# A change to a kernel

A Trainium2 kernel in raw Bass. Each change is traced through the code before it is run; then its result is given, and at the end why.

## The inputs

From the reference program:

~~~python
kernel_name = 'mk_xattn_ffn_d2_seqx_r8_e258b0'
~~~

The reference program's inputs, by name, type and shape:

~~~text
x: float32 [4, 256, 256]
ctx_1024: float32 [4, 256, 128]
fside_BxS2xS2_0: float32 [4, 256, 256]
L0_xattn_Wq: float32 [128, 128]
L0_xattn_bq: float32 [128]
L0_xattn_Wk: float32 [128, 128]
L0_xattn_bk: float32 [128]
L0_ffn_w_fc: float32 [1024, 256]
L0_ffn_w_proj: float32 [256, 1024]
L1_ffn_Wq: float32 [256, 512]
L1_ffn_keys: float32 [4, 128, 2, 64]
L1_ffn_e_down: float32 [2048, 256]
L1_ffn_e_up: float32 [2048, 256]
~~~

## The kernel

This version passes the check below. Parts that the changes do not touch are left out, as marked.

~~~python
from contextlib import ExitStack
import concourse.bass as bass
import numpy as np
from concourse import mybir
ALU = mybir.AluOpType
ACT = mybir.ActivationFunctionType
F32 = mybir.dt.float32
F32R = mybir.dt.float32r
BF16 = mybir.dt.bfloat16
U32 = mybir.dt.uint32
AX = mybir.AxisListType
P = 128
MAGIC = 12582912.0
LN_EPS = 1e-5
SQ_EPS = 1e-6
SQ_MAX = 127.0
# ... lines 17 to 24 left out
def build(nc, x, ctx_1024, fside, wq0, bq0, wk0, bk0, w_fc, w_proj, wq1, keys, e_down, e_up, out):
    B, S, D = x.shape
    C = ctx_1024.shape[2]
    HID = w_fc.shape[0]
    H, NK, _, DK = keys.shape
    E = e_down.shape[0]
    K = 8
    NT = B * S // P
    TPB = S // P
    EROWS = E // NK
    NS = len(SHRINKS)
    CH = 1024
    NBLK = CH // TB_BLOCK
    NCH = 2 * HID * D // P // CH
    NU = NCH * NS
    ctx = ExitStack()
    with ctx:
        def sb(name, shape, dt=F32):
            return ctx.enter_context(nc.sbuf_tensor(name, shape, dt))
        def sem(name):
            return ctx.enter_context(nc.semaphore(name))
        X = sb("X", [P, NT, D])
        CTX = sb("CTX", [P, NT, C])
        GUW = sb("GUW", [P, NT, D])
        ctxT = sb("ctxT", [P, B * S])
        XN = sb("XN", [P, NT, D])
# ... lines 51 to 56 left out
        ident = sb("ident", [P, P])
        identb = sb("identb", [P, P], BF16)
        nidentr = sb("nidentr", [P, P], F32R)
        ones = sb("ones", [P, P])
        magic_bf = sb("magic_bf", [P, 1])
        nmagic = sb("nmagic", [P, 1])
# ... lines 63 to 72 left out
        ARENA = 33 * 1024
        arena = sb("arena", [P, ARENA])
        def cut(at, n, dt=F32):
            v = arena[:, at:at + n]
            return v if dt == F32 else v.bitcast(dt)
        KI = 1024
        W = cut(0, 4 * KI)
        W1T = cut(4 * KI, 2 * KI).rearrange("p (k o) -> p k o", k=2)
        W2T = cut(6 * KI, 2 * KI).rearrange("p (k o) -> p k o", k=HID // P)
        h2T = cut(8 * KI, 8 * KI).rearrange("p (k t) -> p k t", k=HID // P)
# ... lines 83 to 91 left out
        KY = cut(28 * KI, 512).rearrange("p (h c) -> p h c", h=H)
# ... lines 93 to 95 left out
        errm = cut(30 * KI + 512, NBLK * NS).rearrange("p (b j) -> p b j", b=NBLK)
        qs = cut(30 * KI + 768, 10 * NBLK).rearrange("p (s b) -> p s b", s=10)
# ... lines 98 to 117 stand in the diff
        iotaI = cut(13 * KI, 2 * KI, BF16).rearrange("p (j g) -> p j g", g=32)
        oh = cut(15 * KI, 2 * KI, BF16).rearrange("p (j g) -> p j g", g=32)
        msk = cut(17 * KI, 1 * KI, BF16).rearrange("p (j g) -> p j g", g=32)
        wc = cut(18 * KI, 3 * KI, BF16).rearrange("p (c j g) -> p c j g", c=3, g=32)
        xT4 = cut(21 * KI, 1 * KI).rearrange("p (s k t) -> p s k t", s=2, k=2)
        qT4 = cut(22 * KI, 2 * KI).rearrange("p (s h t) -> p s h t", s=2, h=H)
# ... lines 124 to 128 left out
        m_xs = sb("m_xs", [P, B, 2])
        sm = sb("sm", [P, B, 2, 2])
        tmpa = sb("tmpa", [P, B, 2])
        tmpb = sb("tmpb", [P, B, 2])
        rsc = sb("rsc", [P, B, 4])
        rin = sb("rin", [P, B, 4])
        m_a = sb("m_a", [P, B])
        sm2 = sb("sm2", [P, B, 2])
        t2a = sb("t2a", [P, B])
        t2b = sb("t2b", [P, B])
        rsc2 = sb("rsc2", [P, B, 4])
# ... lines 140 to 146 left out
        fin = sb("fin", [P, H, K])
        pk = sb("pk", [P, H, K], U32)
        pab = sb("pab", [P, 2, H, K], U32)
        pabf = sb("pabf", [P, 2, H, K])
        isel = sb("isel", [P, 2, H, K])
        hi = sb("hi", [P, H, K])
# ... lines 153 to 159 stand in the diff
            return bank[i][:, :].rearrange("p (a n) -> p a n", a=2)
        ld = {n: sem("ld_" + n) for n in ("x", "ctx", "guw", "w0", "b0", "wfc", "wproj", "wq1", "keys", "ed", "eu")}
        s_const = sem("s_const")
# ... lines 163 to 177 stand in the diff
        def _(sp):
            sp.dma_start(CTX[:, :, :], ctx_1024.rearrange("b (n p) c -> p (b n) c", p=P)).then_inc(ld["ctx"], 16)
# ... lines 180 to 183 left out
            sp.dma_start(X[:, :, :], x.rearrange("b (n p) d -> p (b n) d", p=P)).then_inc(ld["x"], 16)
# ... lines 185 to 187 left out
            sp.dma_start(GUW[:, :, :], fside.rearrange("b (n p) d -> p (b n) d", p=P)).then_inc(ld["guw"], 16)
# ... lines 189 to 201 left out
        def _(pool):
            n = [0]
            def link(ins):
                n[0] += 1
                ins.then_inc(s_pool, 1)
                pool.wait_ge(s_pool, n[0])
# ... lines 208 to 225 left out
            def square_hidden(i):
                m, half = i // 2, i % 2
                pool.wait_ge(s["f1_e"], i + 1)
                pool.tensor_tensor(h2T[:, m, half * 512:half * 512 + 512], hr[:, i % 2, :], hr[:, i % 2, :],
                                   ALU.mult).then_inc(s["hsq"], 1)
# ... lines 231 to 235 left out
            for g in range(NU):
                pool.wait_ge(s["squared"], g + 1)
# ... lines 238 to 240 left out
                pool.tensor_tensor(qf[:, g % 2], sq[:, :, 0:32], sq[:, :, 32:64], ALU.add).then_inc(s["folded"], 1)
                if g % NS == 8 and g // NS + 1 < NCH:
                    split(g // NS + 1)
                if 27 <= g < 35:
# ... lines 245 to 255 stand in the diff
                for k in range(2):
                    for n in range(2):
                        last = pe.transpose(dst[:, k, n * P:n * P + P], src[:, n, k * P:k * P + P], idn)
                return last
            pe.wait_ge(s_const, 1)
# ... lines 261 to 375 left out
                if 41 <= g < 49:
                    ffn1(g - 33)
# ... lines 378 to 453 stand in the diff
                    if i:
                        pe.wait_ge(s["d_q_e"], 2 * b + 1)
# ... lines 456 to 460 left out
                    last.then_inc(s["d_q_t"], 1)
            def sims(b, n):
                t = 2 * b + n
                pe.wait_ge(s["d_q_e"], 2 * b + 2)
                if t:
                    pe.wait_ge(s["d_simread"], t)
# ... lines 467 to 471 left out
                last.then_inc(s["d_sim_t"], 1)
            def experts(b, lo, hi_):
                for i in range(lo, hi_):
                    g = 8 * b + i
                    if g >= 2:
                        pe.wait_ge(s["d_g_e"], g - 1)
                    for r in range(2):
                        for k in range(2):
                            at = (2 * i + r) * P
                            last = pe.matmul(bk2(4 + i % 2)[:, r, :], EDT[:, k, at:at + P], xT4[:, b % 2, k, :],
                                             start=(k == 0), stop=(k == 1))
                    last.then_inc(s["d_g_t"], 1)
# ... lines 484 to 489 stand in the diff
                        pe.wait_ge(s["d_c_e"], u - 1)
                    for g8 in range(8):
                        g = 8 * q + g8
                        for c in range(3):
# ... lines 494 to 526 stand in the diff
            for i in range(2):
                act.wait_ge(s["ctxT_t"], i + 1)
                act.copy(ctxT[:, i * 512:i * 512 + 512], bank[1 + i][:, :]).then_inc(s["ctxT_e"], 1)
            act.wait_ge(s["w0T_t"], 1)
            act.copy(W0[:, 2:4, :], bank[0][:, 0:2 * P].rearrange("p (w c) -> p w c", w=2)).then_inc(s["w0T_e"], 1)
            act.wait_ge(s["keyT_t"], 1)
            act.copy(keysT[:, :, :], bank[3].rearrange("p (h c) -> p h c", h=H)).then_inc(s["keyT_e"], 1)
            act.wait_ge(ld["b0"], 32)
            for w in range(2):
                for half in range(2):
                    act.wait_ge(s["qk_t"], 2 * w + half + 1)
                    act.activation(qkT[:, w, half * 512:half * 512 + 512], bank[2 * w + half], ACT.Identity,
                                   bias=(bq, bk)[w][:, 0:1]).then_inc(s["qk_e"], 1)
            def std(b, n, name):
                act.wait_ge(s[name + "_var"], b + 1)
                act.activation(rstd[:, n * b:n * b + n], mv[:, n * b:n * b + n, 1], ACT.Sqrt,
                               bias=lneps[:, 0:1]).then_inc(s[name + "_std"], 1)
# ... lines 544 to 590 left out
            for g in range(NU):
# ... lines 592 to 614 left out
                if 26 <= g < 34:
                    relu(g - 26)
# ... lines 617 to 659 stand in the diff
                for i in range(2):
                    act.wait_ge(s["d_q_t"], 2 * b + i + 1)
                    act.copy(qT4[:, b % 2, 2 * i:2 * i + 2, :], bk2(6)).then_inc(s["d_q_e"], 1)
            def gate(b, lo, hi_):
                for i in range(lo, hi_):
                    g = 8 * b + i
                    act.wait_ge(s["d_g_t"], g + 1)
# ... lines 667 to 678 stand in the diff
            def link(ins):
                n[0] += 1
                ins.then_inc(s_dve, 1)
                dve.wait_ge(s_dve, n[0])
            def ln_stats(b, nt, name):
                for t in range(nt * b, nt * b + nt):
                    ins = dve.bn_stats(stats[:, t, :], X[:, t, :])
                link(ins)
                for t in range(nt * b, nt * b + nt):
                    ins = dve.bn_aggr(mv[:, t, :], stats[:, t, :])
                ins.then_inc(s[name + "_var"], 1)
            def ln_apply(b, nt, name):
                if nt == NT:
                    dve.wait_ge(s[name + "_std"], 1)
                else:
                    dve.wait_ge(s[name + "_std"], b + 1)
                link(dve.reciprocal(rstd[:, nt * b:nt * b + nt], rstd[:, nt * b:nt * b + nt]))
                for t in range(nt * b, nt * b + nt):
                    ins = dve.tensor_scalar(XN[:, t, :], X[:, t, :], mv[:, t, 0:1], rstd[:, t:t + 1],
                                            ALU.subtract, ALU.mult)
                    if nt == NT and t % 2:
                        ins.then_inc(s[name], 1)
                if nt != NT:
                    ins.then_inc(s[name], 1)
# ... lines 703 to 764 left out
            for g in range(NU):
# ... lines 766 to 781 left out
                if g == 9:
                    for b in range(B):
                        dve.wait_ge(s["attn_t"], b + 1)
                        xb = X[:, 2 * b:2 * b + 2, :]
# ... lines 786 to 789 left out
                if g == 12:
# ... lines 791 to 795 left out
                    for b in range(B):
                        ln_apply(b, 2, "ln2")
# ... lines 798 to 800 left out
                    quantise(g // NS - 1)
# ... lines 802 to 906 stand in the diff
                        ins = dve.max(s12[:, h, a, :], bank[a][:, h * NK:h * NK + NK])
                link(ins)
                for h in range(H):
# ... lines 910 to 915 stand in the diff
                for h in range(H):
                    ins = dve.max(fin[:, h, :], flat[:, h, :])
                link(ins)
                for h in range(H):
                    ins = dve.max_index(pk[:, h, :], fin[:, h, :], flat[:, h, :])
                dve.tensor_scalar(coef[:, :, :], fin[:, :, :], 0.0, None, ALU.max)
# ... lines 922 to 927 stand in the diff
                i8 = iota8[:, 0, :].unsqueeze(1).to_broadcast([P, H * K, K])
                for a in range(2):
                    e3 = eqs.rearrange("p h k j -> p (h k) j")
                    sel = pabf[:, a].rearrange("p h k -> p (h k)").unsqueeze(2).to_broadcast([P, H * K, K])
                    link(dve.tensor_tensor(e3, i8, sel, ALU.is_equal))
# ... lines 933 to 935 left out
                pv = pack[:, :, :].rearrange("p f (h k) -> p f h k", h=H)
                link(dve.tensor_scalar(hi[:, :, :], isel[:, 0], float(EROWS), float(NK - 1), ALU.is_ge, ALU.mult))
                dve.tensor_tensor(pv[:, 1], isel[:, 1], hi[:, :, :], ALU.max)
                dve.tensor_scalar(pv[:, 0], isel[:, 0], float(EROWS - 1), slot16[:, 0:1], ALU.min, ALU.add)
                link(dve.tensor_copy(pv[:, 2], coef[:, :, :]))
# ... lines 941 to 953 stand in the diff
                ins.then_inc(s["d_onehot"], 1)
            def weigh(t):
                b, i = t // 2, t % 2
                dve.wait_ge(s["d_g_e"], 8 * b + 8)
                if t >= 2:
                    dve.wait_ge(s["d_up_t"], t - 1)
                gv = G[:, b % 2, :, i * P:i * P + P].rearrange("p e (s g) -> p g s e", s=4)
                pv = PR[:, i, :, :].rearrange("p e (s g) -> p g s e", s=4)
                for q in range(4):
                    dve.wait_ge(s["d_c_t"], 4 * t + q + 1)
                    cv = bank[2 + q % 2][:, :].rearrange("p (g s e) -> p g s e", g=8, s=4)
                    dve.tensor_tensor(pv[:, 8 * q:8 * q + 8], cv, gv[:, 8 * q:8 * q + 8], ALU.mult
                                      ).then_inc(s["d_c_e"], 1)
            def result(t):
                dve.wait_ge(s["d_up_t"], t + 1)
# ... lines 969 to 979 stand in the diff
def kernel(**inputs):
# ... lines 981 to 994 left out
~~~

## The check

Each version is built for the chip and then run in the instruction-level simulator with its race detector on. The run must end, and the outputs must be finite and agree with the reference within bounds. A version can fail by a data race, a semaphore race, a deadlock, NaN or inf, wrong values, a read of memory that it has not written, or a refusal by the build. The simulator fills memory that was never written with NaN and refuses most reads of bytes that still belong to an earlier tile.

## Change 1, to the kernel above

~~~diff
--- before.py
+++ after.py
@@ -98,20 +98,23 @@
         qkT = cut(8 * KI, 2 * KI).rearrange("p (w t) -> p w t", w=2)
         att = cut(10 * KI, 2 * KI).rearrange("p (n m) -> p n m", n=NT)
         attT = cut(12 * KI, 2 * KI).rearrange("p (n m) -> p n m", n=NT)
-        xs = cut(0, 2 * KI).rearrange("p (n d) -> p n d", n=NT)
-        ws = cut(2 * KI, 2 * KI).rearrange("p (n d) -> p n d", n=NT)
-        xwq = cut(4 * KI, 2 * KI, BF16).rearrange("p (b w n d) -> p b w n d", b=B, w=2, n=2)
-        xwT = cut(6 * KI, 2 * KI, BF16).rearrange("p (b w k t) -> p b w k t", b=B, w=2, k=2)
-        hh = cut(8 * KI, 2 * KI).rearrange("p (n o) -> p n o", n=NT)
-        wsb = cut(10 * KI, 1 * KI).rearrange("p (b o) -> p b o", b=B)
-        sg = cut(11 * KI, 1 * KI).rearrange("p (n i) -> p n i", n=NT)
-        av = cut(12 * KI, 1 * KI).rearrange("p (n i) -> p n i", n=NT)
-        a2 = cut(13 * KI, 2 * KI).rearrange("p (b w n i) -> p b w n i", b=B, w=2, n=2)
-        a2q = cut(15 * KI, 1 * KI, BF16).rearrange("p (b w n i) -> p b w n i", b=B, w=2, n=2)
-        a2T = cut(16 * KI, 1 * KI, BF16).rearrange("p (b w t) -> p b w t", b=B, w=2)
-        dg = cut(18 * KI, 2 * KI).rearrange("p (b k r c) -> p b k r c", b=B, k=2, r=2)
-        dw = cut(20 * KI, 1 * KI).rearrange("p (b k c) -> p b k c", b=B, k=2)
-        yy = cut(22 * KI, 2 * KI).rearrange("p (n o) -> p n o", n=NT)
+        def cset(at, n, dt=F32):
+            return arena[:, 25 * KI:33 * KI].rearrange("p (s n) -> p s n", s=2)[:, :, at:at + n] if dt == F32 else \
+                arena[:, 25 * KI:33 * KI].bitcast(dt).rearrange("p (s n) -> p s n", s=2)[:, :, 2 * at:2 * at + 2 * n]
+        xs = cset(0, 512).rearrange("p s (n d) -> p s n d", n=2)
+        ws = cset(512, 512).rearrange("p s (n d) -> p s n d", n=2)
+        hh = xs
+        yy = ws
+        xwq = cset(1024, 512, BF16).rearrange("p s (w n d) -> p s w n d", w=2, n=2)
+        a2 = cset(1024, 512).rearrange("p s (w n i) -> p s w n i", w=2, n=2)
+        xwT = cset(1536, 512, BF16).rearrange("p s (w k t) -> p s w k t", w=2, k=2)
+        wsb = cset(2048, 256)
+        sg = cset(2304, 256).rearrange("p s (n i) -> p s n i", n=2)
+        av = cset(2560, 256).rearrange("p s (n i) -> p s n i", n=2)
+        a2q = cset(2816, 256, BF16).rearrange("p s (w n i) -> p s w n i", w=2, n=2)
+        a2T = cset(3072, 256, BF16).rearrange("p s (w t) -> p s w t", w=2)
+        dg = cset(3328, 512).rearrange("p s (k r c) -> p s k r c", k=2, r=2)
+        dw = cset(3840, 256).rearrange("p s (k c) -> p s k c", k=2)
         G = cut(0, 8 * KI).rearrange("p (s e t) -> p s e t", s=2, e=EROWS)
         PR = cut(8 * KI, 4 * KI).rearrange("p (s e t) -> p s e t", s=2, e=EROWS)
         iotaJ = cut(12 * KI, 1 * KI, BF16).rearrange("p (j g) -> p j g", g=32)
@@ -153,7 +156,7 @@
         coef = sb("coef", [P, H, K])
         cres = sb("cres", [P, H, K])
         pack = sb("pack", [P, 5, H * K], BF16)
-        packT = sb("packT", [P, 5, H * K], BF16)
+        packT = ctxT[:, 0:5 * H * K].bitcast(BF16).rearrange("p (s f k) -> p s f k", s=2, f=5)
         pair = [ctx.enter_context(nc.psum_tensor(f"pair{i}", [P, 1024], F32)) for i in range(4)]
         bank = [pair[i // 2][:, i % 2 * 512:i % 2 * 512 + 512] for i in range(8)]
         def bk2(i):
@@ -163,15 +166,19 @@
         s_pool = sem("s_pool")
         s_dve = sem("s_dve")
         s_act = sem("s_act")
+        F2_BANK = (4, 5, 7, 3)
         names = """w0T_t w0T_e ctxT_t ctxT_e keyT_t keyT_e qk_t qk_e energy_t negmax probs_exp probs xT_t xT_e
             attT_t attT_e attn_t x1 ln1_var ln1_std ln1 guwT_t guwT_e ln2_var ln2_std ln2 x2T_t x2T_e edT_t edT_e
             scaled absolute part1 part2 y_act y_dve clipped diff squared folded reduced wquant wT_t wT_e f1_t f1_e hsq f2_t x2
-            ln3_var ln3_std ln3 c_xT_t c_ratio c_root c_diag c_bc_t c_pre c_quant c_qT_t c_qT_e c_h_t c_wsb c_h
-            c_silu c_a c_aT_t c_ratio2 c_root2 c_diag2 c_bc2_t c_pre2 c_quant2 c_q2T_t c_q2T_e c_y_t c_wsb2 x3
-            ln4_var ln4_std ln4 d_xT_t d_xT_e d_q_t d_q_e d_sim_t d_simread d_g_t d_g_e d_onehot d_c_t d_c_e
+            ln3_var ln3_std ln3 c_xT_t c_ratio c_root c_diag c_bc_t c_pre c_quant c_qT_t c_qT_e c_ws_t c_h_t c_wsb c_h
+            c_silu c_a c_aT_t c_ratio2 c_root2 c_diag2 c_bc2_t c_pre2 c_quant2 c_q2T_t c_q2T_e c_ws2_t c_y_t c_wsb2 x3
+            ln4_var ln4_std ln4 d_xT_t d_xT_e d_q_t d_q_e d_sim_t d_simread d_g_t d_g_e d_packed d_onehot d_onehot_p d_c_t d_c_e
             d_up_t d_y stored0 stored1""".split()
         s = {n: sem("s_" + n) for n in names}
         block = ctx.enter_context(nc.Block())
+        OHP = 56
+        def cbank(b):
+            return 7 if b == 1 else 6
         def on_act(g):
             return 0 < g < NU and g % 2 == 1
         @block.sync
@@ -245,11 +252,19 @@
                     square_hidden(g - 27)
                 if 43 <= g < 51:
                     square_hidden(g - 35)
-            pool.wait_ge(s["x3"], B)
+            pool.wait_ge(s["x2"], B)
             pool.iota(iotaJ, pattern=[[1, 64], [0, 32]], base=0, channel_multiplier=0,
                       allow_small_or_imprecise_dtypes=True)
             pool.iota(iotaI, pattern=[[1, P], [0, 32]], base=0, channel_multiplier=0,
                       allow_small_or_imprecise_dtypes=True).then_inc(s_const, 1)
+            pool.wait_ge(s_const, 2)
+            for t in range(NT):
+                pool.wait_ge(s["d_packed"], t + 1)
+                if t:
+                    pool.wait_ge(s["d_c_t"], 4 * t)
+                pool.tensor_tensor(oh[:, NK - OHP:NK, :], iotaI[:, NK - OHP:NK, :],
+                                   packT[:, t % 2, 1, :].unsqueeze(1).to_broadcast([P, OHP, 32]), ALU.is_equal
+                                   ).then_inc(s["d_onehot_p"], 1)
         @block.tensor
         def _(pe):
             def t4(dst, src, idn):
@@ -378,76 +393,79 @@
             w_transposed(NCH - 1)
             pe.wait_ge(s["wT_e"], 8)
             pe.wait_ge(s["hsq"], 16)
-            for b in range(B):
-                if b < 2:
-                    pe.wait_ge(s["squared"], NU - 1)
-                else:
-                    pe.wait_ge(s["squared"], NU)
+            def ffn2(b):
+                pe.wait_ge(s["squared"], NU)
                 for n in range(2):
                     at = b * S + n * P
                     for k in range(HID // P):
-                        last = pe.matmul(bk2(4 + b)[:, n, :], h2T[:, k, at:at + P], W2T[:, k, :],
+                        last = pe.matmul(bk2(F2_BANK[b])[:, n, :], h2T[:, k, at:at + P], W2T[:, k, :],
                                          start=(k == 0), stop=(k == HID // P - 1))
                 last.then_inc(s["f2_t"], 1)
-            for b in range(B):
+            def c_x_transposed(b):
                 pe.wait_ge(s["ln3"], b + 1)
-                t4(bk2(b), XN[:, 2 * b:2 * b + 2, :], ident[:, :]).then_inc(s["c_xT_t"], 1)
-            for b in range(B):
+                if b >= 2:
+                    pe.wait_ge(s["x3"], b - 1)
+                    pe.wait_ge(s["d_q_e"], 2 * (b - 2) + 4)
+                t4(bk2(cbank(b)), XN[:, 2 * b:2 * b + 2, :], ident[:, :]).then_inc(s["c_xT_t"], 1)
+            def c_factors(b):
                 pe.wait_ge(s["c_diag"], b + 1)
-                pe.wait_ge(s["x2"], b + 1)
                 for k in range(2):
                     for r in range(2):
-                        last = pe.matmul(bk2(4 + b)[:, r, k * P:k * P + P], ones[:, :], dg[:, b, k, r, :],
+                        last = pe.matmul(bk2(cbank(b))[:, r, k * P:k * P + P], ones[:, :], dg[:, b % 2, k, r, :],
                                          start=True, stop=True)
                 last.then_inc(s["c_bc_t"], 1)
-            for b in range(B):
+            def c_quantised_transposed(b):
                 pe.wait_ge(s["c_quant"], b + 1)
-                qv = bank[b][:, :].bitcast(BF16).rearrange("p (w k t) -> p w k t", w=2, k=2)
+                qv = bank[cbank(b)].bitcast(BF16).rearrange("p (w k t) -> p w k t", w=2, k=2)
                 for w in range(2):
-                    last = t4(qv[:, w], xwq[:, b, w], identb[:, :])
+                    last = t4(qv[:, w], xwq[:, b % 2, w], identb[:, :])
                 last.then_inc(s["c_qT_t"], 1)
-            for b in range(B):
+            def c_row_scales(b):
                 pe.wait_ge(s["c_qT_e"], b + 1)
+                for k in range(2):
+                    last = pe.matmul(bank[cbank(b)][:, k * P:k * P + P], ones[:, :], dw[:, b % 2, k, :],
+                                     start=True, stop=True)
+                last.then_inc(s["c_ws_t"], 1)
+            def c_first(b):
+                pe.wait_ge(s["c_wsb"], b + 1)
                 for n in range(2):
                     for k in range(2):
-                        pe.matmul(bk2(b)[:, n, :], xwT[:, b, 0, k, n * P:n * P + P], xwT[:, b, 1, k, :],
-                                  start=(k == 0), stop=(k == 1))
-                pe.wait_ge(s["c_pre"], b + 1)
-                for k in range(2):
-                    last = pe.matmul(bank[4 + b][:, k * P:k * P + P], ones[:, :], dw[:, b, k, :],
-                                     start=True, stop=True)
+                        last = pe.matmul(bk2(cbank(b))[:, n, :], xwT[:, b % 2, 0, k, n * P:n * P + P],
+                                         xwT[:, b % 2, 1, k, :], start=(k == 0), stop=(k == 1))
                 last.then_inc(s["c_h_t"], 1)
-            for b in range(B):
+            def c_a_transposed(b):
                 pe.wait_ge(s["c_a"], b + 1)
                 for n in range(2):
-                    last = pe.transpose(bank[b][:, n * P:n * P + P], av[:, 2 * b + n, :], ident[:, :])
+                    last = pe.transpose(bank[cbank(b)][:, n * P:n * P + P], av[:, b % 2, n, :], ident[:, :])
                 last.then_inc(s["c_aT_t"], 1)
-            for b in range(B):
+            def c_factors2(b):
                 pe.wait_ge(s["c_diag2"], b + 1)
                 for r in range(2):
-                    last = pe.matmul(bank[4 + b][:, r * P:r * P + P], ones[:, :], dg[:, b, 0, r, :],
+                    last = pe.matmul(bank[cbank(b)][:, r * P:r * P + P], ones[:, :], dg[:, b % 2, 0, r, :],
                                      start=True, stop=True)
                 last.then_inc(s["c_bc2_t"], 1)
-            for b in range(B):
+            def c_quantised2_transposed(b):
                 pe.wait_ge(s["c_quant2"], b + 1)
-                qv = bank[b][:, 0:256].bitcast(BF16).rearrange("p (w n t) -> p w n t", w=2, n=2)
+                qv = bank[cbank(b)][:, 0:256].bitcast(BF16).rearrange("p (w n t) -> p w n t", w=2, n=2)
                 for w in range(2):
                     for n in range(2):
-                        last = pe.transpose(qv[:, w, n, :], a2q[:, b, w, n, :], identb[:, :])
+                        last = pe.transpose(qv[:, w, n, :], a2q[:, b % 2, w, n, :], identb[:, :])
                 last.then_inc(s["c_q2T_t"], 1)
-            for b in range(B):
+            def c_row_scales2(b):
                 pe.wait_ge(s["c_q2T_e"], b + 1)
+                for k in range(2):
+                    last = pe.matmul(bank[cbank(b)][:, k * P:k * P + P], ones[:, :], dw[:, b % 2, k, :],
+                                     start=True, stop=True)
+                last.then_inc(s["c_ws2_t"], 1)
+            def c_second(b):
+                pe.wait_ge(s["c_wsb2"], b + 1)
                 for n in range(2):
-                    pe.matmul(bk2(b)[:, n, :], a2T[:, b, 0, n * P:n * P + P], a2T[:, b, 1, :], start=True, stop=True)
-                pe.wait_ge(s["c_pre2"], b + 1)
-                for k in range(2):
-                    last = pe.matmul(bank[4 + b][:, k * P:k * P + P], ones[:, :], dw[:, b, k, :],
+                    last = pe.matmul(bk2(cbank(b))[:, n, :], a2T[:, b % 2, 0, n * P:n * P + P], a2T[:, b % 2, 1, :],
                                      start=True, stop=True)
                 last.then_inc(s["c_y_t"], 1)
             def pre(b):
                 pe.wait_ge(s["ln4"], b + 1)
-                if b:
-                    pe.wait_ge(s["d_q_e"], 2 * b)
+                pe.wait_ge(s["x3"], max(b + 1, min(2, B)))
                 t4(bk2(6), XN[:, 2 * b:2 * b + 2, :], ident[:, :]).then_inc(s["d_xT_t"], 1)
                 pe.wait_ge(s["d_xT_e"], b + 1)
                 for i in range(2):
@@ -484,6 +502,7 @@
             def scatter(b, n):
                 t = 2 * b + n
                 pe.wait_ge(s["d_onehot"], t + 1)
+                pe.wait_ge(s["d_onehot_p"], t + 1)
                 for q in range(4):
                     u = 4 * t + q
                     if u >= 2:
@@ -494,33 +513,92 @@
                             last = pe.matmul(bank[2 + q % 2][:, g8 * 64:g8 * 64 + 64], oh[:, :, g], wc[:, c, :, g],
                                              start=(c == 0), stop=(c == 2))
                     last.then_inc(s["d_c_t"], 1)
-            def up(b, n):
+            def up(b, n, lo, hi_):
                 t = 2 * b + n
-                pe.wait_ge(s["d_c_e"], 4 * t + 4)
-                if t:
-                    pe.wait_ge(s["d_y"], t)
-                for e in range(EROWS):
+                if lo == 0:
+                    pe.wait_ge(s["d_c_e"], 4 * t + 4)
+                    if t:
+                        pe.wait_ge(s["d_y"], t)
+                    else:
+                        pe.wait_ge(s["x3"], 2)
+                for e in range(lo, hi_):
                     last = pe.matmul(bk2(7)[:, n, :], PR[:, n, e, :], EU[:, e, :], start=(e == 0),
                                      stop=(e == EROWS - 1))
-                last.then_inc(s["d_up_t"], 1)
+                if hi_ == EROWS:
+                    last.then_inc(s["d_up_t"], 1)
             pe.wait_ge(ld["wq1"], 16)
             pe.wait_ge(ld["eu"], 16)
-            pe.wait_ge(s["x3"], B)
+            ffn2(0)
+            ffn2(1)
+            c_x_transposed(0)
+            ffn2(2)
+            c_factors(0)
+            c_x_transposed(1)
+            ffn2(3)
+            c_quantised_transposed(0)
+            c_factors(1)
+            c_row_scales(0)
+            c_first(0)
+            c_quantised_transposed(1)
+            c_row_scales(1)
+            c_first(1)
+            c_a_transposed(0)
+            c_a_transposed(1)
+            c_factors2(0)
+            c_factors2(1)
+            c_quantised2_transposed(0)
+            c_quantised2_transposed(1)
+            c_row_scales2(0)
+            c_second(0)
+            c_row_scales2(1)
+            c_second(1)
             pre(0)
             sims(0, 0)
             experts(0, 0, 8)
             for b in range(B):
+                ahead, mlp = b + 1 < B, b + 2 < B
                 sims(b, 1)
                 scatter(b, 0)
-                up(b, 0)
-                if b + 1 < B:
+                if ahead:
                     pre(b + 1)
-                    experts(b + 1, 0, 4)
+                if mlp:
+                    c_x_transposed(b + 2)
+                up(b, 0, 0, EROWS // 2)
+                if mlp:
+                    c_factors(b + 2)
+                up(b, 0, EROWS // 2, EROWS)
+                if ahead:
+                    experts(b + 1, 0, 2)
+                if mlp:
+                    c_quantised_transposed(b + 2)
+                if ahead:
+                    experts(b + 1, 2, 3)
+                if mlp:
+                    c_row_scales(b + 2)
+                if ahead:
+                    experts(b + 1, 3, 4)
+                if mlp:
+                    c_first(b + 2)
                 scatter(b, 1)
-                if b + 1 < B:
+                if mlp:
+                    c_a_transposed(b + 2)
+                if ahead:
                     sims(b + 1, 0)
-                    experts(b + 1, 4, 8)
-                up(b, 1)
+                    experts(b + 1, 4, 6)
+                if mlp:
+                    c_factors2(b + 2)
+                if ahead:
+                    experts(b + 1, 6, 7)
+                if mlp:
+                    c_quantised2_transposed(b + 2)
+                if ahead:
+                    experts(b + 1, 7, 8)
+                if mlp:
+                    c_row_scales2(b + 2)
+                up(b, 1, 0, EROWS // 2)
+                if mlp:
+                    c_second(b + 2)
+                up(b, 1, EROWS // 2, EROWS)
         @block.scalar
         def _(act):
             act.wait_ge(s_const, 1)
@@ -617,43 +695,39 @@
                 if 42 <= g < 50:
                     relu(g - 34)
             weights_out(NCH - 1)
-            for b in range(B):
-                std(b, 2, "ln3")
-            for b in range(B):
+            def c_root(b):
                 act.wait_ge(s["c_ratio"], b + 1)
                 act.activation(sm[:, b, 1, :], tmpa[:, b, :], ACT.Sqrt).then_inc(s["c_root"], 1)
-            for b in range(B):
+            def c_integers(b):
                 act.wait_ge(s["c_pre"], b + 1)
-                act.activation(xwq[:, b, 0], xs[:, 2 * b:2 * b + 2, :], ACT.Identity, bias=nmagic[:, 0:1])
-                act.activation(xwq[:, b, 1], ws[:, 2 * b:2 * b + 2, :], ACT.Identity,
+                act.activation(xwq[:, b % 2, 0], xs[:, b % 2], ACT.Identity, bias=nmagic[:, 0:1])
+                act.activation(xwq[:, b % 2, 1], ws[:, b % 2], ACT.Identity,
                                bias=nmagic[:, 0:1]).then_inc(s["c_quant"], 1)
-            for b in range(B):
+            def c_integers_out(b):
                 act.wait_ge(s["c_qT_t"], b + 1)
-                act.copy(xwT[:, b].rearrange("p w k t -> p (w k t)"), bank[b][:, :].bitcast(BF16)
+                act.copy(xwT[:, b % 2].rearrange("p w k t -> p (w k t)"), bank[cbank(b)].bitcast(BF16)
                          ).then_inc(s["c_qT_e"], 1)
-            for b in range(B):
-                act.wait_ge(s["c_h_t"], b + 1)
-                act.copy(wsb[:, b, :], bank[4 + b][:, 0:256]).then_inc(s["c_wsb"], 1)
-            for b in range(B):
+            def c_row_scales_out(b):
+                act.wait_ge(s["c_ws_t"], b + 1)
+                act.copy(wsb[:, b % 2, :], bank[cbank(b)][:, 0:256]).then_inc(s["c_wsb"], 1)
+            def c_silu(b):
                 act.wait_ge(s["c_h"], b + 1)
-                act.activation(sg[:, 2 * b:2 * b + 2, :], hh[:, 2 * b:2 * b + 2, 0:C], ACT.Silu
-                               ).then_inc(s["c_silu"], 1)
-            for b in range(B):
+                act.activation(sg[:, b % 2], hh[:, b % 2, :, 0:C], ACT.Silu).then_inc(s["c_silu"], 1)
+            def c_root2(b):
                 act.wait_ge(s["c_ratio2"], b + 1)
                 act.activation(sm2[:, b, 1:2], t2a[:, b:b + 1], ACT.Sqrt).then_inc(s["c_root2"], 1)
-            for b in range(B):
+            def c_integers2(b):
                 act.wait_ge(s["c_pre2"], b + 1)
-                act.activation(a2q[:, b].rearrange("p w n i -> p (w n i)"), a2[:, b].rearrange("p w n i -> p (w n i)"),
+                act.activation(a2q[:, b % 2].rearrange("p w n i -> p (w n i)"),
+                               a2[:, b % 2].rearrange("p w n i -> p (w n i)"),
                                ACT.Identity, bias=nmagic[:, 0:1]).then_inc(s["c_quant2"], 1)
-            for b in range(B):
+            def c_integers2_out(b):
                 act.wait_ge(s["c_q2T_t"], b + 1)
-                act.copy(a2T[:, b].rearrange("p w t -> p (w t)"), bank[b][:, 0:256].bitcast(BF16)
+                act.copy(a2T[:, b % 2].rearrange("p w t -> p (w t)"), bank[cbank(b)][:, 0:256].bitcast(BF16)
                          ).then_inc(s["c_q2T_e"], 1)
-            for b in range(B):
-                act.wait_ge(s["c_y_t"], b + 1)
-                act.copy(wsb[:, b, :], bank[4 + b][:, 0:256]).then_inc(s["c_wsb2"], 1)
-            for b in range(B):
-                std(b, 2, "ln4")
+            def c_row_scales2_out(b):
+                act.wait_ge(s["c_ws2_t"], b + 1)
+                act.copy(wsb[:, b % 2, :], bank[cbank(b)][:, 0:256]).then_inc(s["c_wsb2"], 1)
             def queries(b):
                 act.wait_ge(s["d_xT_t"], b + 1)
                 act.copy(xT4[:, b % 2], bk2(6)).then_inc(s["d_xT_e"], 1)
@@ -667,12 +741,71 @@
                     if b >= 2:
                         act.wait_ge(s["d_c_e"], 8 * (b - 1))
                     act.activation(G[:, b % 2, 2 * i:2 * i + 2, :], bk2(4 + i % 2), ACT.Silu).then_inc(s["d_g_e"], 1)
-            act.wait_ge(s["x3"], B)
+            std(0, 2, "ln3")
+            std(1, 2, "ln3")
+            c_root(0)
+            std(2, 2, "ln3")
+            c_root(1)
+            std(3, 2, "ln3")
+            c_integers(0)
+            c_integers_out(0)
+            c_row_scales_out(0)
+            c_integers(1)
+            c_integers_out(1)
+            c_row_scales_out(1)
+            c_silu(0)
+            c_silu(1)
+            c_root2(0)
+            c_root2(1)
+            c_integers2(0)
+            c_integers2(1)
+            c_integers2_out(0)
+            c_row_scales2_out(0)
+            c_integers2_out(1)
+            c_row_scales2_out(1)
+            std(0, 2, "ln4")
+            std(1, 2, "ln4")
             queries(0)
             gate(0, 0, 8)
-            for b in range(1, B):
-                queries(b)
-                gate(b, 0, 8)
+            for b in range(B):
+                ahead, mlp = b + 1 < B, b + 2 < B
+                if ahead:
+                    queries(b + 1)
+                if mlp:
+                    c_root(b + 2)
+                if ahead:
+                    gate(b + 1, 0, 1)
+                if mlp:
+                    c_integers(b + 2)
+                if ahead:
+                    gate(b + 1, 1, 2)
+                if mlp:
+                    c_integers_out(b + 2)
+                if ahead:
+                    gate(b + 1, 2, 3)
+                if mlp:
+                    c_row_scales_out(b + 2)
+                if ahead:
+                    gate(b + 1, 3, 4)
+                if mlp:
+                    c_silu(b + 2)
+                if ahead:
+                    gate(b + 1, 4, 5)
+                if mlp:
+                    c_root2(b + 2)
+                if ahead:
+                    gate(b + 1, 5, 6)
+                if mlp:
+                    c_integers2(b + 2)
+                if ahead:
+                    gate(b + 1, 6, 7)
+                if mlp:
+                    c_integers2_out(b + 2)
+                if ahead:
+                    gate(b + 1, 7, 8)
+                if mlp:
+                    c_row_scales2_out(b + 2)
+                    std(b + 2, 2, "ln4")
         @block.vector
         def _(dve):
             n = [0]
@@ -802,105 +935,104 @@
             for g in range(NU - 3, NU):
                 sum_error(g)
             quantise(NCH - 1)
-            for b in range(B):
+            def x2(b):
                 dve.wait_ge(s["f2_t"], b + 1)
                 xb = X[:, 2 * b:2 * b + 2, :]
-                dve.tensor_tensor(xb, xb, bk2(4 + b), ALU.add).then_inc(s["x2"], 1)
+                dve.tensor_tensor(xb, xb, bk2(F2_BANK[b]), ALU.add).then_inc(s["x2"], 1)
                 dve.wait_ge(s["x2"], b + 1)
                 ln_stats(b, 2, "ln3")
-            for b in range(B):
-                ln_apply(b, 2, "ln3")
-            for b in range(B):
+            def c_ratio(b):
                 dve.wait_ge(s["c_xT_t"], b + 1)
-                link(dve.tensor_reduce(m_xs[:, b, :], bk2(b), AX.X, ALU.max, apply_absolute_value=True))
+                link(dve.tensor_reduce(m_xs[:, b, :], bk2(cbank(b)), AX.X, ALU.max, apply_absolute_value=True))
                 dve.tensor_scalar(tmpa[:, b, :], m_xs[:, b, :], SQ_EPS, None, ALU.max)
                 link(dve.tensor_scalar(tmpb[:, b, :], m_ws[:, b, :], SQ_EPS, None, ALU.max))
                 link(dve.reciprocal(tmpb[:, b, :], tmpb[:, b, :]))
                 dve.tensor_tensor(tmpa[:, b, :], tmpa[:, b, :], tmpb[:, b, :], ALU.mult).then_inc(s["c_ratio"], 1)
-            for b in range(B):
+            def c_diag(b):
                 dve.wait_ge(s["c_root"], b + 1)
                 link(dve.tensor_scalar(sm[:, b, 1, :], sm[:, b, 1, :], SQ_EPS, None, ALU.max))
                 link(dve.reciprocal(sm[:, b, 0, :], sm[:, b, 1, :]))
                 for k in range(2):
                     for r in range(2):
-                        ins = dve.tensor_scalar(dg[:, b, k, r, :], ident[:, :], sm[:, b, r, k:k + 1], None, ALU.mult)
+                        ins = dve.tensor_scalar(dg[:, b % 2, k, r, :], ident[:, :], sm[:, b, r, k:k + 1], None,
+                                                ALU.mult)
                 ins.then_inc(s["c_diag"], 1)
             def row_scales(m, inv):
                 link(dve.tensor_scalar(m, m, SQ_EPS, float(np.float32(1.0 / SQ_MAX)), ALU.max, ALU.mult))
                 link(dve.reciprocal(inv, m))
-            for b in range(B):
+            def c_round(b):
                 dve.wait_ge(s["c_bc_t"], b + 1)
                 sl = slice(2 * b, 2 * b + 2)
-                dve.tensor_tensor(xs[:, sl, :], XN[:, sl, :], bk2(4 + b)[:, 0:1, :].to_broadcast([P, 2, D]), ALU.mult)
-                link(dve.tensor_tensor(ws[:, sl, :], GUW[:, sl, :], bk2(4 + b)[:, 1:2, :].to_broadcast([P, 2, D]),
-                                       ALU.mult))
-                dve.tensor_reduce(rsc[:, b, 0:2], xs[:, sl, :], AX.X, ALU.max, apply_absolute_value=True)
-                link(dve.tensor_reduce(rsc[:, b, 2:4], ws[:, sl, :], AX.X, ALU.max, apply_absolute_value=True))
+                xv, wv = xs[:, b % 2], ws[:, b % 2]
+                bc = bk2(cbank(b))
+                dve.tensor_tensor(xv, XN[:, sl, :], bc[:, 0:1, :].to_broadcast([P, 2, D]), ALU.mult)
+                link(dve.tensor_tensor(wv, GUW[:, sl, :], bc[:, 1:2, :].to_broadcast([P, 2, D]), ALU.mult))
+                dve.tensor_reduce(rsc[:, b, 0:2], xv, AX.X, ALU.max, apply_absolute_value=True)
+                link(dve.tensor_reduce(rsc[:, b, 2:4], wv, AX.X, ALU.max, apply_absolute_value=True))
                 row_scales(rsc[:, b, :], rin[:, b, :])
-                for w, v in enumerate((xs, ws)):
+                for w, v in enumerate((xv, wv)):
                     for i in range(2):
-                        vt = v[:, 2 * b + i, :]
-                        ins = dve.tensor_scalar(vt, vt, rin[:, b, 2 * w + i:2 * w + i + 1], SQ_MAX, ALU.mult, ALU.min)
+                        ins = dve.tensor_scalar(v[:, i, :], v[:, i, :], rin[:, b, 2 * w + i:2 * w + i + 1], SQ_MAX,
+                                                ALU.mult, ALU.min)
                 link(ins)
                 for k in range(2):
-                    dve.tensor_scalar(dw[:, b, k, :], ident[:, :], rsc[:, b, 2 + k:3 + k], None, ALU.mult)
-                dve.tensor_scalar(xs[:, sl, :], xs[:, sl, :], -SQ_MAX, MAGIC, ALU.max, ALU.add)
-                dve.tensor_scalar(ws[:, sl, :], ws[:, sl, :], -SQ_MAX, MAGIC, ALU.max, ALU.add
-                                  ).then_inc(s["c_pre"], 1)
-            for b in range(B):
-                dve.wait_ge(s["c_wsb"], b + 1)
+                    dve.tensor_scalar(dw[:, b % 2, k, :], ident[:, :], rsc[:, b, 2 + k:3 + k], None, ALU.mult)
+                dve.tensor_scalar(xv, xv, -SQ_MAX, MAGIC, ALU.max, ALU.add)
+                dve.tensor_scalar(wv, wv, -SQ_MAX, MAGIC, ALU.max, ALU.add).then_inc(s["c_pre"], 1)
+            def c_h(b):
+                dve.wait_ge(s["c_h_t"], b + 1)
+                dve.wait_ge(s["c_quant"], b + 1)
                 for i in range(2):
-                    ins = dve.scalar_tensor_tensor(hh[:, 2 * b + i, :], bk2(b)[:, i, :], rsc[:, b, i:i + 1],
-                                                   wsb[:, b, :], ALU.mult, ALU.mult)
+                    ins = dve.scalar_tensor_tensor(hh[:, b % 2, i, :], bk2(cbank(b))[:, i, :], rsc[:, b, i:i + 1],
+                                                   wsb[:, b % 2, :], ALU.mult, ALU.mult)
                 ins.then_inc(s["c_h"], 1)
-            for b in range(B):
+            def c_a(b):
                 dve.wait_ge(s["c_silu"], b + 1)
-                sl = slice(2 * b, 2 * b + 2)
-                dve.tensor_tensor(av[:, sl, :], sg[:, sl, :], hh[:, sl, C:2 * C], ALU.mult).then_inc(s["c_a"], 1)
-            for b in range(B):
+                dve.tensor_tensor(av[:, b % 2], sg[:, b % 2], hh[:, b % 2, :, C:2 * C], ALU.mult
+                                  ).then_inc(s["c_a"], 1)
+            def c_ratio2(b):
                 dve.wait_ge(s["c_aT_t"], b + 1)
-                link(dve.tensor_reduce(m_a[:, b:b + 1], bank[b][:, 0:256], AX.X, ALU.max, apply_absolute_value=True))
+                link(dve.tensor_reduce(m_a[:, b:b + 1], bank[cbank(b)][:, 0:256], AX.X, ALU.max,
+                                       apply_absolute_value=True))
                 dve.tensor_scalar(t2a[:, b:b + 1], m_a[:, b:b + 1], SQ_EPS, None, ALU.max)
                 link(dve.tensor_scalar(t2b[:, b:b + 1], m_w2[:, b:b + 1], SQ_EPS, None, ALU.max))
                 link(dve.reciprocal(t2b[:, b:b + 1], t2b[:, b:b + 1]))
                 dve.tensor_tensor(t2a[:, b:b + 1], t2a[:, b:b + 1], t2b[:, b:b + 1], ALU.mult
                                   ).then_inc(s["c_ratio2"], 1)
-            for b in range(B):
+            def c_diag2(b):
                 dve.wait_ge(s["c_root2"], b + 1)
                 link(dve.tensor_scalar(sm2[:, b, 1:2], sm2[:, b, 1:2], SQ_EPS, None, ALU.max))
                 link(dve.reciprocal(sm2[:, b, 0:1], sm2[:, b, 1:2]))
                 for r in range(2):
-                    ins = dve.tensor_scalar(dg[:, b, 0, r, :], ident[:, :], sm2[:, b, r:r + 1], None, ALU.mult)
+                    ins = dve.tensor_scalar(dg[:, b % 2, 0, r, :], ident[:, :], sm2[:, b, r:r + 1], None, ALU.mult)
                 ins.then_inc(s["c_diag2"], 1)
-            for b in range(B):
+            def c_round2(b):
                 dve.wait_ge(s["c_bc2_t"], b + 1)
                 sl = slice(2 * b, 2 * b + 2)
-                bc = bank[4 + b][:, 0:256].rearrange("p (r c) -> p r c", r=2)
-                dve.tensor_tensor(a2[:, b, 0], av[:, sl, :], bc[:, 0:1, :].to_broadcast([P, 2, C]), ALU.mult)
-                link(dve.tensor_tensor(a2[:, b, 1], CTX[:, sl, :], bc[:, 1:2, :].to_broadcast([P, 2, C]), ALU.mult))
-                a4 = a2[:, b].rearrange("p w n i -> p (w n) i")
+                bc = bank[cbank(b)][:, 0:256].rearrange("p (r c) -> p r c", r=2)
+                dve.tensor_tensor(a2[:, b % 2, 0], av[:, b % 2], bc[:, 0:1, :].to_broadcast([P, 2, C]), ALU.mult)
+                link(dve.tensor_tensor(a2[:, b % 2, 1], CTX[:, sl, :], bc[:, 1:2, :].to_broadcast([P, 2, C]),
+                                       ALU.mult))
+                a4 = a2[:, b % 2].rearrange("p w n i -> p (w n) i")
                 link(dve.tensor_reduce(rsc2[:, b, :], a4, AX.X, ALU.max, apply_absolute_value=True))
                 row_scales(rsc2[:, b, :], rin2[:, b, :])
                 for i in range(4):
                     ins = dve.tensor_scalar(a4[:, i, :], a4[:, i, :], rin2[:, b, i:i + 1], SQ_MAX, ALU.mult, ALU.min)
                 link(ins)
                 for k in range(2):
-                    dve.tensor_scalar(dw[:, b, k, :], ident[:, :], rsc2[:, b, 2 + k:3 + k], None, ALU.mult)
+                    dve.tensor_scalar(dw[:, b % 2, k, :], ident[:, :], rsc2[:, b, 2 + k:3 + k], None, ALU.mult)
                 dve.tensor_scalar(a4, a4, -SQ_MAX, MAGIC, ALU.max, ALU.add).then_inc(s["c_pre2"], 1)
-            for b in range(B):
-                dve.wait_ge(s["c_wsb2"], b + 1)
+            def x3(b):
+                dve.wait_ge(s["c_y_t"], b + 1)
                 for i in range(2):
-                    ins = dve.scalar_tensor_tensor(yy[:, 2 * b + i, :], bk2(b)[:, i, :], rsc2[:, b, i:i + 1],
-                                                   wsb[:, b, :], ALU.mult, ALU.mult)
+                    ins = dve.scalar_tensor_tensor(yy[:, b % 2, i, :], bk2(cbank(b))[:, i, :], rsc2[:, b, i:i + 1],
+                                                   wsb[:, b % 2, :], ALU.mult, ALU.mult)
                 link(ins)
                 xb = X[:, 2 * b:2 * b + 2, :]
-                dve.tensor_tensor(xb, xb, yy[:, 2 * b:2 * b + 2, :], ALU.add).then_inc(s["x3"], 1)
+                dve.tensor_tensor(xb, xb, yy[:, b % 2], ALU.add).then_inc(s["x3"], 1)
                 dve.wait_ge(s["x3"], b + 1)
                 ln_stats(b, 2, "ln4")
-            for b in range(B):
-                ln_apply(b, 2, "ln4")
-            dve.wait_ge(s_const, 2)
-            def route(t):
+            def top8(t):
                 dve.wait_ge(s["d_sim_t"], t + 1)
                 for h in range(H):
                     for a in range(2):
@@ -910,6 +1042,7 @@
                     for a in range(2):
                         ins = dve.max_index(i12[:, h, a, :], s12[:, h, a, :], bank[a][:, h * NK:h * NK + NK])
                 ins.then_inc(s["d_simread"], 1)
+            def pair_top8(t):
                 link(dve.tensor_tensor(sums, s12[:, :, 0, :].unsqueeze(3).to_broadcast([P, H, K, K]),
                                        s12[:, :, 1, :].unsqueeze(2).to_broadcast([P, H, K, K]), ALU.add))
                 flat = sums.rearrange("p h k j -> p h (k j)")
@@ -922,6 +1055,7 @@
                 dve.wait_ge(s["d_simread"], t + 1)
                 dve.tensor_copy(i12f[:, :, :, :], i12[:, :, :, :])
                 link(ins)
+            def look_up(t):
                 dve.tensor_scalar(pab[:, 0], pk[:, :, :], 3, None, ALU.logical_shift_right)
                 link(dve.tensor_scalar(pab[:, 1], pk[:, :, :], 7, None, ALU.bitwise_and))
                 link(dve.tensor_copy(pabf[:, :, :, :], pab[:, :, :, :]))
@@ -941,13 +1075,15 @@
                 link(dve.tensor_tensor(cres[:, :, :], coef[:, :, :], pv[:, 2], ALU.subtract))
                 link(dve.tensor_copy(pv[:, 3], cres[:, :, :]))
                 link(dve.tensor_tensor(pv[:, 4], cres[:, :, :], pv[:, 3], ALU.subtract))
-                link(dve.transpose(packT[:, :, :].rearrange("p f k -> p (f k)"),
-                                   pack[:, :, :].rearrange("p f k -> p (f k)")))
+                dve.transpose(packT[:, t % 2].rearrange("p f k -> p (f k)"),
+                              pack[:, :, :].rearrange("p f k -> p (f k)")).then_inc(s["d_packed"], 1)
+            def one_hots(t):
+                dve.wait_ge(s["d_packed"], t + 1)
                 def over(f, cols):
-                    return packT[:, f, :].unsqueeze(1).to_broadcast([P, cols, 32])
+                    return packT[:, t % 2, f, :].unsqueeze(1).to_broadcast([P, cols, 32])
                 if t:
                     dve.wait_ge(s["d_c_t"], 4 * t)
-                dve.tensor_tensor(oh, iotaI, over(1, P), ALU.is_equal)
+                dve.tensor_tensor(oh[:, 0:NK - OHP, :], iotaI[:, 0:NK - OHP, :], over(1, NK - OHP), ALU.is_equal)
                 link(dve.tensor_tensor(msk, iotaJ, over(0, 64), ALU.is_equal))
                 for c in range(3):
                     ins = dve.tensor_tensor(wc[:, c], msk, over(2 + c, 64), ALU.mult)
@@ -969,11 +1105,71 @@
                 if t >= 2:
                     dve.wait_ge(s[f"stored{t % 2}"], 16 * (t // 2))
                 dve.tensor_tensor(yo[:, t % 2, :], X[:, t, :], bk2(7)[:, t % 2, :], ALU.add).then_inc(s["d_y"], 1)
-            for t in range(NT):
-                route(t)
+            x2(0)
+            ln_apply(0, 2, "ln3")
+            x2(1)
+            c_ratio(0)
+            ln_apply(1, 2, "ln3")
+            c_diag(0)
+            x2(2)
+            c_ratio(1)
+            c_round(0)
+            c_diag(1)
+            x2(3)
+            c_round(1)
+            c_h(0)
+            for b in (2, 3):
+                ln_apply(b, 2, "ln3")
+            c_h(1)
+            for step in (c_a, c_ratio2, c_diag2, c_round2, x3):
+                step(0)
+                step(1)
+            for b in (0, 1):
+                ln_apply(b, 2, "ln4")
+            dve.wait_ge(s_const, 2)
+            top8(0)
+            pair_top8(0)
+            look_up(0)
+            one_hots(0)
+            for b in range(B):
+                ahead, mlp = b + 1 < B, b + 2 < B
+                t = 2 * b
+                if b:
+                    result(t - 1)
                 weigh(t)
-                if t:
-                    result(t - 1)
+                top8(t + 1)
+                if mlp:
+                    c_ratio(b + 2)
+                pair_top8(t + 1)
+                if mlp:
+                    c_diag(b + 2)
+                look_up(t + 1)
+                if mlp:
+                    c_round(b + 2)
+                one_hots(t + 1)
+                result(t)
+                if mlp:
+                    c_h(b + 2)
+                weigh(t + 1)
+                if mlp:
+                    c_a(b + 2)
+                if ahead:
+                    top8(t + 2)
+                if mlp:
+                    c_ratio2(b + 2)
+                if ahead:
+                    pair_top8(t + 2)
+                if mlp:
+                    c_diag2(b + 2)
+                if ahead:
+                    look_up(t + 2)
+                if mlp:
+                    c_round2(b + 2)
+                if ahead:
+                    one_hots(t + 2)
+                if mlp:
+                    x3(b + 2)
+                    ln_apply(b + 2, 2, "ln4")
             result(NT - 1)
 _INS = ["x", "ctx_1024", "fside_BxS2xS2_0", "L0_xattn_Wq", "L0_xattn_bq", "L0_xattn_Wk", "L0_xattn_bk",
         "L0_ffn_w_fc", "L0_ffn_w_proj", "L1_ffn_Wq", "L1_ffn_keys", "L1_ffn_e_down", "L1_ffn_e_up"]
~~~

### Trace

1. Hunks in diff order.
   - Arena views: the c-phase buffers move into `cset`, arena 25K..33K floats, as two sets of 4K indexed by `b % 2`. `hh` aliases `xs`, `yy` aliases `ws`, and `a2` aliases `xwq`.
   - `packT` becomes a two-slot bf16 view of `ctxT`.
   - New `F2_BANK = (4, 5, 7, 3)`, `cbank` (7 for b=1, else 6), `OHP = 56`, and semaphores `c_ws_t`, `c_ws2_t`, `d_packed`, `d_onehot_p`.
   - Pool: the iotas wait on `x2` instead of `x3`. A new loop writes `oh[:, 72:128]`.
   - Tensor: the per-phase loops become functions, and an explicit order interleaves ffn2, c steps and d steps.
   - `scatter` gains a wait; `up` is split by `lo, hi_`.
   - Scalar: same restructuring, with `wsb` evacuated before the product.
   - Vector: `route` is split into `top8`, `pair_top8`, `look_up` and `one_hots`, with a new order.

2. Shapes. `qT4` has 2K floats for s=2, h=H, and `pack` has H*K columns; with t=256, H=4 and H*K=32. `cset(1024, 512, BF16)` takes columns 2048..3072 of a set of 8192 bf16: w=2, n=2, d=256, correct. The last view, `dw`, ends at 3840+256=4096, exactly one set. `packT` takes 160 floats, which is 320 bf16 = 2*5*32. The views are consistent.

3. Does an alias inside a set destroy live data? `hh` overwrites `xs` in `c_h`, which waits `c_quant >= b+1`, after ACT has read `xs`. `a2` overwrites `xwq` in `c_round2`. That comes after `c_bc2_t`, a PE increment issued after `c_quantised_transposed(b)`, and matmuls complete in program order. `yy` overwrites `ws` long after `c_quant`. These close.

4. Arena regions outside the sets. `iotaJ` and `iotaI` (12K..15K) lie on `h2T` (8K..16K). `pool.wait_ge(s["x2"], B)` follows `f2_t >= 4`, so all ffn2 reads are over. Set 0 (25K..29K) covers `KY`, and set 1 (29K..33K) covers `errm` and `qs`. The remaining neighbours are in left-out lines and cannot be judged.

5. `packT` reuse: can DVE overwrite slot t%2 while Pool still reads t-2? `weigh(t-2)` precedes `look_up(t)` on DVE and waits `d_c_t >= 4(t-2)+4`. `scatter(t-2)` waits `d_onehot_p >= t-1`. Closed. Pool's `oh` write waits `d_c_t >= 4t`, so scatter t-1 has finished reading. Its operands are all SBUF bf16, so GpSimd touches no PSUM.

6. PSUM before ffn2. `bk2(i)` returns `bank[i]` as two halves of 256, so each call is one physical bank. ffn2 targets banks 4, 5, 7 and 3. PE has waited `wT_e >= 8`, `hsq >= 16` and `squared >= NU`. The last weight transpose also depends on DVE's last `quantise`, so the earlier evacuations visible here are over.

7. Start of the new PE order, with banks:
   - `ffn2(0)` bank 4, `ffn2(1)` bank 5;
   - `c_x_transposed(0)` bank 6, waits `ln3 >= 1`;
   - `ffn2(2)` bank 7, raises `f2_t` to 3;
   - `c_factors(0)` bank 6, waits `c_diag >= 1`;
   - `c_x_transposed(1)` bank 7, waits `ln3 >= 2`;
   - `ffn2(3)` bank 3.

   Bank 7 therefore holds the b=2 FFN output when `c_x_transposed(1)` writes it. Question: does some wait make that write follow DVE's read?

8. DVE order: `x2(0)`, `ln_apply(0)`, `x2(1)`, `c_ratio(0)`, `ln_apply(1)`, `c_diag(0)`, `x2(2)`, `c_ratio(1)`. The reader of bank 7 is `dve.tensor_tensor(xb, xb, bk2(F2_BANK[b]), ALU.add)` in `x2(2)`. `ln_apply(1)` is called with nt=2, so its final `ins.then_inc(s[name], 1)` brings `ln3` to 2. That is before `x2(2)` is issued. `c_diag(0)` brings `c_diag` to 1, also before it.

9. Every wait PE meets before the bank 7 transpose is thus satisfied by DVE work that precedes `x2(2)`. The additional waits in `c_x_transposed` sit under `if b >= 2`, so b=1 gets none. `x2` reaching 3 is awaited by nobody on PE, and the old `pe.wait_ge(s["x2"], b + 1)` of the factors loop is gone. ACT gives no path either: `c_root(0)` comes before `std(2)`. Nothing orders `t4(bk2(7), ...)` against the read of `bk2(7)` in `x2(2)`.

10. By timing the two also meet. After `c_diag` reaches 1, PE issues four short matmuls and then the transposes into bank 7, while DVE goes straight to the 512-column add from bank 7. The Trainium skill's PSUM page says that a TensorE write and a VectorE access to one bank and quadrant at the same time is a collision, with no arbitration. If the write lands first, X for b=2 gets transposed XN in place of the FFN output.

11. Could a deadlock come earlier? `ln_apply(1)` needs `std(1)`, which ACT issues before `c_root(0)`. `c_diag(0)` needs `c_root(0)`, which needs `c_ratio(0)`, already done. `x2(2)` needs `f2_t` 3, issued by PE before `c_factors(0)`. `c_root(1)` follows `std(2)`, which needs only the statistics from `x2(2)`. No cycle stands before the conflict.

12. Other bank sharing. b=0 on bank 6 has no ffn2 output there. For b>=2, `c_x_transposed` waits `d_q_e >= 2(b-2)+4` and `x3 >= b-1`. `pre` waits `x3`, and the first `up` on bank 7 waits `x3 >= 2`. Those close.

13. Weighing: the arena views and the split one-hot close on printed lines. Bank 7 between `x2(2)` and `c_x_transposed(1)` does not. The missing order is structural and present on every schedule, and it is met early in the new phase. The race detector is expected to report this PSUM conflict before any output comparison could show wrong values.

Verdict before the run: it fails with a data race (chance of passing: 4 in 100).

### Result

The version was refused by the build.

~~~text
AssertionError: tensor_tensor on nc.gpsimd: is_equal with in0 dt.bfloat16, in1 dt.bfloat16 and out dt.bfloat16 has no Pool-engine datapath: with a floating-point out the Pool engine runs only pow, or add, subtract and mult on floating-point inputs (neuron-cc: NCC_IBIR766 "the Pool engine only supports pow/add/subtract/mult for float TensorTensor", or NCC_IXCG966 / NCC_IXCG083 when in0 is a 32- or 64-bit integer); use nc.vector.tensor_tensor
  line 1188, in kernel: build(nc, *args, out)
  line 208, in build: @block.gpsimd
  line 265, in _: pool.tensor_tensor(oh[:, NK - OHP:NK, :], iotaI[:, NK - OHP:NK, :],
~~~

## Trying a fix

The build refuses the `pool.tensor_tensor` into `oh[:, NK - OHP:NK, :]`, line 265 of the trace: `ALU.is_equal` on bf16 inputs with bf16 out has no Pool datapath. Change 1 moved `OHP` = 56 of the one-hot columns there. `scatter` takes `oh` as a bf16 matmul operand, so the comparison needs an engine that can run it, and the message names `nc.vector.tensor_tensor`. The full-width DVE comparison returns; the Pool loop, its semaphore and the wait in `scatter` go. No other printed Pool comparison exists. The refusal hid the fault of step 9: `c_x_transposed(1)` writes bank 7 unordered against `x2(2)`. A wait for `x2` >= 3 before it is the missing edge; it keeps the banks and the interleaving.

~~~diff
--- before.py
+++ after.py
@@ -173,9 +173,8 @@
             ln3_var ln3_std ln3 c_xT_t c_ratio c_root c_diag c_bc_t c_pre c_quant c_qT_t c_qT_e c_ws_t c_h_t c_wsb c_h
             c_silu c_a c_aT_t c_ratio2 c_root2 c_diag2 c_bc2_t c_pre2 c_quant2 c_q2T_t c_q2T_e c_ws2_t c_y_t c_wsb2 x3
-            ln4_var ln4_std ln4 d_xT_t d_xT_e d_q_t d_q_e d_sim_t d_simread d_g_t d_g_e d_packed d_onehot d_onehot_p d_c_t d_c_e
+            ln4_var ln4_std ln4 d_xT_t d_xT_e d_q_t d_q_e d_sim_t d_simread d_g_t d_g_e d_packed d_onehot d_c_t d_c_e
             d_up_t d_y stored0 stored1""".split()
         s = {n: sem("s_" + n) for n in names}
         block = ctx.enter_context(nc.Block())
-        OHP = 56
         def cbank(b):
             return 7 if b == 1 else 6
@@ -258,12 +257,4 @@
             pool.iota(iotaI, pattern=[[1, P], [0, 32]], base=0, channel_multiplier=0,
                       allow_small_or_imprecise_dtypes=True).then_inc(s_const, 1)
-            pool.wait_ge(s_const, 2)
-            for t in range(NT):
-                pool.wait_ge(s["d_packed"], t + 1)
-                if t:
-                    pool.wait_ge(s["d_c_t"], 4 * t)
-                pool.tensor_tensor(oh[:, NK - OHP:NK, :], iotaI[:, NK - OHP:NK, :],
-                                   packT[:, t % 2, 1, :].unsqueeze(1).to_broadcast([P, OHP, 32]), ALU.is_equal
-                                   ).then_inc(s["d_onehot_p"], 1)
         @block.tensor
         def _(pe):
@@ -503,5 +494,4 @@
                 t = 2 * b + n
                 pe.wait_ge(s["d_onehot"], t + 1)
-                pe.wait_ge(s["d_onehot_p"], t + 1)
                 for q in range(4):
                     u = 4 * t + q
@@ -534,4 +524,5 @@
             ffn2(2)
             c_factors(0)
+            pe.wait_ge(s["x2"], 3)
             c_x_transposed(1)
             ffn2(3)
@@ -1084,5 +1075,5 @@
                 if t:
                     dve.wait_ge(s["d_c_t"], 4 * t)
-                dve.tensor_tensor(oh[:, 0:NK - OHP, :], iotaI[:, 0:NK - OHP, :], over(1, NK - OHP), ALU.is_equal)
+                dve.tensor_tensor(oh, iotaI, over(1, P), ALU.is_equal)
                 link(dve.tensor_tensor(msk, iotaJ, over(0, 64), ALU.is_equal))
                 for c in range(3):
~~~

The comparison is again the DVE form that passed before, and `d_onehot` follows all of `oh` in DVE order. The `x2` wait cannot deadlock: `x2(2)` needs only `f2_t` 3, which `ffn2(2)` raises earlier on PE, and DVE reaches it through `c_diag(0)`, whose factors wait on bank 6 comes later. The rest of the interleaving closes on printed lines. The remaining risk is arena space named only in left-out lines that the two sets at 25K to 33K may overlap. Chance of passing: 80 in 100.

The patched version passed the check.

The run confirms that the patched version builds and agrees with the reference; it was not run on a chip. The patch cures the refusal and gives up the 56 one-hot columns on Pool. Since the floating-point `ALU.mult` is allowed there, a product into `wc` could have kept Pool busy. The `x2` wait was not tested alone; it holds PE until `x2(2)` has read bank 7. Another entry in `F2_BANK` might also separate the two. Whether buffers named only in left-out lines overlap the two sets at 25K to 33K cannot be read here; on that point only the passing run speaks.

## Why change 1 failed

The rule that decides the case comes from the message: with a floating-point output, Pool's tensor_tensor runs only pow, or add, subtract and mult on floating-point inputs. Before the change the whole one-hot comparison ran on Vector, and Pool's printed tensor_tensor calls only multiplied and added. Shapes, ordering and bank use play no part in the refusal.

On a chip. The build refuses this version, so no program exists and nothing reaches a chip.

The trace in hindsight. The verdict was right that the version fails and wrong about how: the build refused it, and no race was reported. Step 5 was where the fault was missed. It looked at the new Pool instruction and said "Its operands are all SBUF bf16, so GpSimd touches no PSUM". It tested memory placement and ordering, and assumed that the operation was legal. The tensor_tensor calls printed on Pool in the passing kernel use only `ALU.mult` and `ALU.add`, so the comparison was new among the operations printed for that engine and called for a check. A refusal comes before any simulated access, so it ranks above every race.

The bank 7 finding of steps 7 to 10 follows from the printed lines: no wait puts `c_x_transposed(1)` after the read in `x2(2)`. No run showed it, since the failing version was never simulated and the patched version has the missing wait. Step 13's expectation that the race detector would report this conflict was not met, because the build stopped first. Its statement that the split one-hot closes on printed lines holds for the ordering only: the Pool half of the split is the refused instruction. Its statement that the arena views close on printed lines also says too much, since step 4 had left the neighbours in left-out lines unjudged.

To carry over. When a change puts all or part of a tensor_tensor on Pool, check the ALU operation together with the input and output dtypes against what Pool runs, as well as memory and ordering. A comparison with a floating-point output, such as bf16, is refused, while the message allows a multiply on floating-point inputs.
